# A change to a kernel

A Trainium2 kernel in raw Bass for eight cores. Each change is traced through the code before it is run; then its result is given, and at the end why.

## The inputs

From the reference program:

~~~python
kernel_name = 'mk_seq_preln_d1_jaxref_2048_41bc7e'
def setup_inputs(seed: int = 0):
    np.random.seed(seed)
    _w = jnp.asarray
    def _L0_attn_setup():
        import jax, jax.numpy as jnp
        import numpy as np
        B, S, DIM = (2, 2048, 2048)
        H, HD = (16, 128)
        WIN = 512
        ROPE_BASE = 10000.0
        INIT_STD = 0.02
        def _rope(x, cos, sin):
            x1 = x[..., 0::2]
            x2 = x[..., 1::2]
            c = cos[None, None]
            s = sin[None, None]
            r1 = x1 * c - x2 * s
            r2 = x1 * s + x2 * c
            return jnp.stack([r1, r2], axis=-1).reshape(x.shape)
        key = jax.random.key(seed)
        ks = jax.random.split(key, 5)
        x = jax.random.normal(ks[0], (B, S, DIM), dtype=jnp.float32)
        Wq = jax.random.normal(ks[1], (DIM, DIM), dtype=jnp.float32) * INIT_STD
        Wk = jax.random.normal(ks[2], (DIM, DIM), dtype=jnp.float32) * INIT_STD
        Wv = jax.random.normal(ks[3], (DIM, DIM), dtype=jnp.float32) * INIT_STD
        Wo = jax.random.normal(ks[4], (DIM, DIM), dtype=jnp.float32) * INIT_STD
        return {'x': x, 'Wq': Wq, 'Wk': Wk, 'Wv': Wv, 'Wo': Wo}
    _L0_attn_in = _L0_attn_setup()
    def _L0_ffn_setup():
        import jax, jax.numpy as jnp
        import numpy as np
        key = jax.random.key(seed)
        k1, k2, k3, k4, k5 = jax.random.split(key, 5)
        B, L, H, N = (2, 2048, 2048, 8192)
        x = jax.random.normal(k1, (B, L, H), dtype=jnp.float32)
        W0 = jax.random.normal(k2, (N, H), dtype=jnp.float32) * (1.0 / np.sqrt(H))
        bias0 = jax.random.normal(k3, (N,), dtype=jnp.float32) * 0.02
        W1 = jax.random.normal(k4, (H, N), dtype=jnp.float32) * (1.0 / np.sqrt(N))
        bias1 = jax.random.normal(k5, (H,), dtype=jnp.float32) * 0.02
        return {'x': x, 'W0': W0, 'bias0': bias0, 'W1': W1, 'bias1': bias1}
    _L0_ffn_in = _L0_ffn_setup()
    _d = {
        "L0_attn_x": _L0_attn_in["x"],
        "L0_attn_Wq": _L0_attn_in["Wq"],
        "L0_attn_Wk": _L0_attn_in["Wk"],
        "L0_attn_Wv": _L0_attn_in["Wv"],
        "L0_attn_Wo": _L0_attn_in["Wo"],
        "L0_ffn_W0": _L0_ffn_in["W0"],
        "L0_ffn_bias0": _L0_ffn_in["bias0"],
        "L0_ffn_W1": _L0_ffn_in["W1"],
        "L0_ffn_bias1": _L0_ffn_in["bias1"],
    }
    _x0 = _d["L0_attn_x"]
    _d["L0_attn_x"] = jax.random.normal(jax.random.fold_in(jax.random.key(seed), 1), (2, 8192, 2048), dtype=_x0.dtype)
    del _x0
    return _d
~~~

## The kernel

This version passes the check below. Parts that the changes do not touch are left out, as marked.

~~~python
import numpy as np
import ml_dtypes
from contextlib import ExitStack
import concourse.bass as bass
import concourse.mybir as mybir
from concourse.bass_utils import run_bass_kernel_spmd
F32 = mybir.dt.float32
BF16 = mybir.dt.bfloat16
U16 = mybir.dt.uint16
AF = mybir.ActivationFunctionType
OP = mybir.AluOpType
BF = ml_dtypes.bfloat16
B, S, D, H, HD, WIN = 2, 8192, 2048, 16, 128, 512
TOWN = 2048
CTX = TOWN + WIN
DFF = 8192
SCALE = float(HD) ** -0.5
NEGM = -1.0e9
EPS = 1e-5
NU = 8
NT1 = CTX // 128
NT2 = TOWN // 128
NPROJ = 28 * NU
NITEM = NPROJ + 4 * NT2
NSTEP = 32 * NU
NGRP = NSTEP // 4
WR1 = 8
WR2 = 5
NKC, NVC, NQC = 6, 6, 4
KB = 1024
def proj_items():
    items = []
    for u in range(NU):
        for b in range(5):
            items += [("K", u, b, 0), ("K", u, b, 1), ("V", u, b, 0), ("V", u, b, 1)]
            if b:
                items += [("Q", u, b, 0), ("Q", u, b, 1)]
    for t in range(NT2):
        items += [("Y", t, fc, 0) for fc in range(4)]
    return items
ITEMS = proj_items()
ITEM_AT = {it: k for k, it in enumerate(ITEMS)}
LAST_OF_BLOCK = {(u, b): max(k for k, it in enumerate(ITEMS[:NPROJ]) if it[1:3] == (u, b))
                 for u in range(NU) for b in range(5)}
ROPES = [k for k, it in enumerate(ITEMS) if it[0] in "KQ"]
ROPE_NO = {k: r for r, k in enumerate(ROPES)}
VS = [k for k, it in enumerate(ITEMS) if it[0] == "V"]
V_NO = {k: r for r, k in enumerate(VS)}
DREL = [k for k, it in enumerate(ITEMS) if it[0] != "V"]
DREL_NO = {k: r for r, k in enumerate(DREL)}
def step_of(i):
    u, r = divmod(i, 32)
    qb, r = divmod(r, 8)
    hh, qc = divmod(r, 4)
    return u, qb, hh, qc
def last_step(u, qb):
    return (u * 4 + qb) * 8 + 7
def step_slot(i):
    u, r = divmod(i, 32)
    if u == 0:
        pos = 23 + r * 23 / 32
    elif u == 1:
        pos = 46 + r * 6 / 8
    else:
        pos = 28 * u + 14 + r * 7 / 8
    return int(4 * pos)
def ln_slot(t):
    b, j = divmod(t, 4)
    return (2, 6, 10, 13)[j] if b == 1 else 16 + 24 * (b - 2) + 6 * j + 1
def plan():
    at = {}
    for i in range(NSTEP):
        h = step_slot(i)
        assert h not in at
        at[h] = i
    for d in range(4):
        at[step_slot(NSTEP - 1) + 4 * (d + 1)] = NSTEP + d
    lns = {ln_slot(t): t for t in range(4, NT1)}
    lds = {ln_slot(t) + 2: t for t in range(4, NT1)}
    ev = [("X", t) for t in range(4)]
    ev += [("LS", 0), ("LC", 0), ("X", 4), ("TB", 0), ("LS", 1), ("LT", 0), ("LC", 1), ("X", 5),
           ("LS", 2), ("LT", 1), ("LD", 0), ("LC", 2), ("X", 6), ("LS", 3), ("LT", 2), ("LD", 1),
           ("LC", 3), ("X", 7), ("LT", 3), ("LD", 2), ("LD", 3),
           ("LS", 4), ("LC", 4), ("X", 8), ("TB", 1), ("LS", 5)]
    blocks = {4 * LAST_OF_BLOCK[(u, b)] + 4: 5 * u + b for u in range(NU) for b in range(5)}
    turn = {}
    outs = {}
    lnr = {4 * (NPROJ + 4 * t + 4) + 1: t for t in range(NT2 - 1)}
    lnp = {4 * (NPROJ + 4 * t + 4) + 2 * j + 2: (t, j) for t in range(NT2 - 1) for j in range(4)}
    lt2 = []
    for h in range(4 * NITEM):
        k, q = divmod(h, 4)
        i = at.get(h)
        if q == 0 and k:
            ev.append(("RA", k - 1))
        if h in lds:
            ev.append(("LD", lds[h]))
        if i is not None:
            if i >= 7 and (i - 7) % 4 == 0:
                ev.append(("M", (i - 7) // 4))
            if i < NSTEP:
                ev.append(("S", i))
            if 1 <= i <= NSTEP:
                ev.append(("E", i - 1))
        if q == 0 and k >= 2 and ITEMS[k - 2][0] in "KQ":
            ev.append(("RD", k - 2))
        if q == 0 and k and ITEMS[k - 1][0] == "Y":
            ev.append(("RD", k - 1))
            if ITEMS[k - 1][2] == 3:
                ev.append(("LA", ITEMS[k - 1][1]))
        if i is not None:
            if 2 <= i <= NSTEP + 1:
                ev.append(("N", i - 2))
            if 3 <= i <= NSTEP + 2:
                turn[h + 1] = i - 3
            if i >= 7 and (i - 7) % 4 == 0:
                outs[h + 1] = (i - 7) // 4
        if h in lns:
            t = lns[h]
            ev.append(("LT", t))
            if t + 1 < NT1:
                ev.append(("LC", t + 1))
            if t + 2 < NT1:
                ev.append(("LS", t + 2))
            if t + 5 < NT1:
                ev.append(("X", t + 5))
            if t + 1 == NT1 - 1:
                ev.append(("MSK", 0))
        if h in blocks and blocks[h] + 2 < 5 * NU:
            ev.append(("TB", blocks[h] + 2))
        ev.append(("P", k, q))
        if h in turn:
            ev.append(("T", turn[h]))
        if h in outs:
            ev.append(("O", outs[h]))
        if h in lnr:
            ev.append(("LR", lnr[h]))
        if h in lnp:
            ev.append(("LP",) + lnp[h])
        if ITEMS[k][0] == "Y" and q == 3:
            w = k - NPROJ
            if w % 4 == 1 and w >= 5:
                lt2.append(("T2", (w - 5) // 4, 0))
            if w % 4 == 2 and w >= 6:
                lt2.append(("T2", (w - 6) // 4, 1))
        if lt2 and h not in turn and h - 1 not in turn:
            ev.append(lt2.pop(0))
    ev += lt2
    ev += [("RD", NITEM - 1), ("LA", NT2 - 1)] + [("LR", NT2 - 1)] + [("LP", NT2 - 1, j) for j in range(4)]
    ev += [("F1", 0, 0), ("T2", NT2 - 1, 0),
           ("F1", 0, 1), ("T2", NT2 - 1, 1)]
    ev += [("F1", 0, n) for n in range(2, 64)]
    ev += [("F2", 0, fc) for fc in range(4)]
    ev += [("F1", 1, n) for n in range(64)]
    ev += [("F2", 1, fc) for fc in range(4)]
    return ev
PLAN = plan()
T_USE = {}
for _e in PLAN:
    if _e[0] in ("T", "T2"):
        T_USE[_e] = len(T_USE)
def evicted(k):
    if ITEMS[k][0] == "V":
        return "sVev", V_NO[k] + 1
    return "sDrel", DREL_NO[k] + 1
def f2_order():
    order = [(t, n) for t in range(8) for n in range(8)]
    order += [(t, n) for n in range(8, 56) for t in range(8)]
    order += [(t, n) for t in range(8) for n in range(56, 64)]
    return order
F2_ORDER = f2_order()
def f2_piece_end(fc_no, q):
    if q >= 14:
        return "sF2", 8 * fc_no + 8
    return "sW1", 13 * fc_no + max(q, 1)
def ring2(j):
    half, r = divmod(j, 128)
    if r < 64:
        return half, "w0", r, 0
    return half, "w1", (r - 64) // 16, (r - 64) % 16
def ring2_end(j):
    half, kind, a, q = ring2(j)
    if kind == "w0":
        return "sF1", 64 * half + a + 1
    return f2_piece_end(4 * half + a, q)
def build_nc():
    nc = bass.Bass("TRN2", target_bir_lowering=False, dynamic_dma_scratch_size=16384)
    def dram_in(name, shape, dtype=F32):
        return nc.dram_tensor(name, shape, dtype, kind="ExternalInput").ap()
# ... lines 190 to 200 left out
    o_sp = nc.dram_tensor("o_sp", [4, 128, 8192], BF16, kind="Internal").ap()
    y_sp = nc.dram_tensor("y_sp", [TOWN, D], F32, kind="Internal").ap()
    l2_sp = nc.dram_tensor("l2_sp", [2, 128, 8, 2048], BF16, kind="Internal").ap()
    out = nc.dram_tensor("out", [TOWN, D], F32, kind="ExternalOutput").ap()
    base = (nc.sbuf_base + 63) // 64 * 64
    def sb(name, cols, dtype, kb):
        return nc.alloc_sbuf_tensor_at(name, [128, cols], dtype, offset=base + int(kb * KB))
    ln1T = [sb(f"ln1T{b}", 8192, BF16, 16 * b) for b in range(5)]
    wr = [sb(f"wr{j}", 2048, BF16, 80 + 4 * j) for j in range(WR1)]
# ... lines 210 to 235 left out
    idm = sb("idm_s", 128, BF16, 204)
# ... lines 237 to 248 left out
    with ctx:
        e = ctx.enter_context
        psA = e(nc.psum_tensor("psA", [128, 1024], F32))
        psB = e(nc.psum_tensor("psB", [128, 1024], F32))
        psS = e(nc.psum_tensor("psS", [128, 1024], F32))
        psTO = e(nc.psum_tensor("psTO", [128, 1024], F32))
        wide = [psA, psB, psS, psTO]
        psS16 = psS.bitcast(BF16)
        psT16 = psTO.bitcast(BF16)
        def bank(n):
            return wide[n // 2][:, (n % 2) * 512:(n % 2) * 512 + 512]
        names = (["sIdm", "sEps", "sB0", "sMsk", "sHal", "sHm", "sSt", "sAl", "sLn", "sLT", "sLda", "sLdb",
# ... lines 261 to 263 left out
                 + [f"sX{j}" for j in range(4)] + [f"sTab{j}" for j in range(2)]
                 + [f"sWr{j}" for j in range(WR1)] + [f"sWf{j}" for j in range(WR2)]
                 + [f"sWo{j}" for j in range(4)] + [f"sOst{j}" for j in range(2)]
                 + [f"sOT{j}" for j in range(2)] + [f"sXy{j}" for j in range(3)]
                 + [f"sYst{j}" for j in range(3)] + [f"sL2s{j}" for j in range(2)]
                 + [f"sYb{j}" for j in range(8)] + [f"sOut{j}" for j in range(8)])
        sem = {n: e(nc.semaphore(n)) for n in names}
        def chunk_end(u, b):
            return last_step(u, min(b, 3))
        with nc.Block() as blk:
            @blk.gpsimd
            def _(p):
                for j in range(6 * NU):
                    u, r = divmod(j, 6)
                    if 1 <= j <= 7:
                        p.wait_ge(sem["sSt"], (2, 3, 3, 5, 6, 14, 14)[j - 1])
                    if j >= WR1:
                        uo, ro = divmod(j - WR1, 6)
                        kind = ("K", "K", "V", "V", "Q", "Q")[ro]
                        which = (0, 1, 1, 1, 0, 1)[ro]
                        p.wait_ge(sem["sP"], ITEM_AT[(kind, uo, 4, which)] + 1)
                    p.dma_start(wr[j % WR1][:], wqkv[j, :, :]).then_inc(sem[f"sWr{j % WR1}"], 16)
                for fc in range(4):
                    p.wait_ge(sem["sP"], LAST_OF_BLOCK[(NU - 1, fc)] + 1)
                    for q in range(4):
                        p.dma_start(wo[fc][:, q * 2048:(q + 1) * 2048],
                                    wo_r[4 * fc + q, :, :]).then_inc(sem[f"sWo{fc}"], 16)
                p.wait_ge(sem["sO"], NGRP)
                for j in range(256):
                    half, kind, a, q = ring2(j)
                    if j < WR2:
                        p.wait_ge(sem["sP"], NPROJ + 24 + 8 * j)
                    else:
                        name, value = ring2_end(j - WR2)
                        p.wait_ge(sem[name], value)
                    src = w0_r[a, :, :] if kind == "w0" else w1_r[16 * a + q, :, :]
                    p.dma_start(wf[j % WR2][:], src).then_inc(sem[f"sWf{j % WR2}"], 16)
            @blk.sync
            def _(s):
                s.dma_start(idm[:], idm_in).then_inc(sem["sIdm"], 16)
                yload = [0]
                def ost_done(grp):
                    for j in range(2):
                        n = (grp - j) // 2 + 1
                        if n > 0:
                            s.wait_ge(sem[f"sOst{j}"], 16 * n)
                def load_yb(ei):
                    half, r = divmod(ei, 32)
                    fc, t = divmod(r, 8)
                    if ei >= 8:
                        s.wait_ge(sem[f"sOut{t}"], 16 * (ei // 8))
                    row = (half * 8 + t) * 128
                    s.dma_start(yb[t][:], y_sp[row:row + 128, fc * 512:(fc + 1) * 512]
                                ).then_inc(sem[f"sYb{t}"], 16)
                for ev in PLAN:
                    if ev[0] == "X":
                        t = ev[1]
                        if t >= 4:
                            s.wait_ge(sem["sLn"], t - 3)
                        s.dma_start(xb[t % 4][:], x_ctx[t * 128:(t + 1) * 128, :]
                                    ).then_inc(sem[f"sX{t % 4}"], 16)
                    elif ev[0] == "TB":
                        n = ev[1]
                        if n >= 2:
                            uo, bo = divmod(n - 2, 5)
                            lastk = max(k for k in ROPES if k <= LAST_OF_BLOCK[(uo, bo)])
                            s.wait_ge(sem["sKQ"], ROPE_NO[lastk] + 1)
                        s.dma_start(tab[n % 2][:], tab_in[n % 5, :, :]
                                    ).then_inc(sem[f"sTab{n % 2}"], 16)
                    elif ev[0] == "MSK":
                        s.wait_ge(sem["sLn"], NT1 - 1)
                        s.dma_start(msk[:], msk_in).then_inc(sem["sMsk"], 16)
                        s.dma_start(hal[:], hal_in).then_inc(sem["sHal"], 16)
# ... lines 337 to 348 left out
                    elif ev[0] == "P" and ev[2] == 0:
                        k = ev[1]
                        w = k - NPROJ
                        if w == -4:
                            s.wait_ge(sem["sP"], LAST_OF_BLOCK[(NU - 2, 4)] + 1)
                            s.dma_start(yt[0][:], x_ctx[WIN:WIN + 128, :]
                                        ).then_inc(sem["sXy0"], 16)
                        if w == -2:
                            s.wait_ge(sem["sP"], ITEM_AT[("K", NU - 1, 4, 1)] + 1)
                            s.dma_start(yt[1][:], x_ctx[WIN + 128:WIN + 256, :]
                                        ).then_inc(sem["sXy1"], 16)
                        if w == 1:
                            s.wait_ge(sem["sP"], NPROJ)
                            s.dma_start(yt[2][:], x_ctx[WIN + 256:WIN + 384, :]
                                        ).then_inc(sem["sXy2"], 16)
# ... lines 364 to 366 left out
                        if w == 18:
                            ost_done(4 * (8 * (NU - 1)) // 4 + 5)
                            s.wait_ge(sem["sP"], NPROJ + 16)
                            s.dma_start(oT[0][:], o_sp[2, :, :]).then_inc(sem["sOT0"], 16)
                        if w == 34:
                            ost_done(NGRP - 1)
                            s.wait_ge(sem["sP"], NPROJ + 32)
                            s.dma_start(oT[1][:], o_sp[3, :, :]).then_inc(sem["sOT1"], 16)
                        if w == 46:
# ... lines 376 to 397 left out
                    elif ev[0] == "F1":
                        if ev[1:] == (0, 60):
                            s.wait_ge(sem["sTc"], len(T_USE))
                            for j in range(3):
                                s.wait_ge(sem[f"sYst{j}"], 16 * ((NT2 - 1 - j) // 3 + 1))
# ... lines 403 to 418 left out
                        if 4 * half + fc < 7:
                            for t in range(8):
                                load_yb(32 * half + 8 * fc + 8 + t)
                for t in range(8):
                    s.wait_ge(sem[f"sOut{t}"], 16 * 8)
            @blk.tensor
            def _(tn):
                tn.wait_ge(sem["sIdm"], 16)
                for ev in PLAN:
                    if ev[0] == "LT":
                        t = ev[1]
                        tn.wait_ge(sem["sLn"], t + 1)
                        if t >= 2:
                            tn.wait_ge(sem["sLda"], t - 1)
                        if t >= 4:
                            tn.wait_ge(sem["sLdb"], t - 3)
                        pt = (psS16, psT16)[t % 2]
                        for ic in range(16):
                            ins = tn.transpose(pt[:, ic * 128:(ic + 1) * 128],
                                               lnb[t % 2][:, ic * 128:(ic + 1) * 128], idm[:])
                        ins.then_inc(sem["sLT"], 1)
                    elif ev[0] == "P":
                        k, q = ev[1:]
                        kind, u, b, x = ITEMS[k]
                        pb = bank(k % 4)
                        if q == 0:
                            if k >= 4:
                                name, value = evicted(k - 4)
                                tn.wait_ge(sem[name], value)
                            if kind in "KVQ":
                                if u == 0 and kind == "K" and x == 0:
                                    tn.wait_ge(sem["sLda"], 4 * (b + 1))
                                    tn.wait_ge(sem["sLdb"], 4 * b + 2)
                                if (kind == "K" and b == 0) or (kind == "Q" and b == 1):
                                    j = 6 * u + x + (4 if kind == "Q" else 0)
                                    tn.wait_ge(sem[f"sWr{j % WR1}"], 16 * (j // WR1 + 1))
                                if kind == "V" and b == 0 and x == 0:
                                    for j in (6 * u + 2, 6 * u + 3):
                                        tn.wait_ge(sem[f"sWr{j % WR1}"], 16 * (j // WR1 + 1))
                            else:
                                if u == 0:
                                    tn.wait_ge(sem[f"sWo{b}"], 64)
                                if u % 4 == 0 and b == 0:
                                    tn.wait_ge(sem[f"sOT{(u // 4) % 2}"], 16 * (u // 8 + 1))
                        if kind in "KQ":
                            w = wr[(6 * u + x + (4 if kind == "Q" else 0)) % WR1]
                            for i in range(4 * q, 4 * q + 4):
                                ins = tn.matmul(pb, w[:, i * 128:(i + 1) * 128],
                                                ln1T[b][:, i * 512:(i + 1) * 512],
                                                start=(i == 0), stop=(i == 15))
                        elif kind == "V":
                            half, i0 = q // 2, q % 2 * 8
                            tt = 2 * x + half
                            pv = pb[:, half * 256:half * 256 + 256]
                            w = wr[(6 * u + 2 + i0 // 8) % WR1]
                            for i in range(i0, i0 + 8):
                                ins = tn.matmul(pv, ln1T[b][:, i * 512 + tt * 128:
                                                            i * 512 + (tt + 1) * 128],
                                                w[:, (i % 8) * 256:(i % 8 + 1) * 256],
                                                start=(i == 0), stop=(i == 15))
                        else:
                            ob = oT[(u // 4) % 2]
                            for h in range(4 * q, 4 * q + 4):
                                ins = tn.matmul(pb, ob[:, h * 512 + (u % 4) * 128:
                                                       h * 512 + (u % 4 + 1) * 128],
                                                wo[b][:, h * 512:(h + 1) * 512],
                                                start=(h == 0), stop=(h == 15))
                        if q == 3:
                            ins.then_inc(sem["sP"], 1)
                    elif ev[0] == "S":
                        i = ev[1]
                        u, qb, hh, qc = step_of(i)
                        if hh == 0 and qc == 0:
                            lastk = ITEM_AT[("Q", u, qb + 1, 1)]
                            tn.wait_ge(sem["sKQ"], ROPE_NO[lastk] + 1)
                        if i:
                            tn.wait_ge(sem["sTtr"], i)
                        else:
                            tn.wait_ge(sem["sLda"], NT1)
                            tn.wait_ge(sem["sLdb"], NT1 - 2)
                        qt = qc_[(4 * u + qb) % NQC][:, hh * 512 + qc * 128:hh * 512 + (qc + 1) * 128]
                        k0 = kc[(5 * u + qb) % NKC]
                        k1 = kc[(5 * u + qb + 1) % NKC]
                        n0 = 512 - qc * 128
                        cuts = sorted({0, n0, 512, 640})
                        for lo, hi in zip(cuts[:-1], cuts[1:]):
                            kt, c0 = (k0, hh * 512 + qc * 128) if lo < n0 else (k1, hh * 512 - n0)
                            ins = tn.matmul(psS[:, lo:hi], qt, kt[:, c0 + lo:c0 + hi],
                                            start=True, stop=True)
                        ins.then_inc(sem["sS"], 1)
                    elif ev[0] == "T":
                        i = ev[1]
# ... lines 511 to 514 left out
                        for j in range(4):
                            ins = tn.transpose(psT16[:, j * 128:(j + 1) * 128],
                                               pex[i % 4][:, j * 128:(j + 1) * 128], idm[:])
                        ins.then_inc(sem["sT"], 1)
                    elif ev[0] == "O":
                        gi = ev[1]
                        u, qb, hh, _q = step_of(4 * gi)
                        tn.wait_ge(sem["sTri"], gi + 1)
                        tn.wait_ge(sem["sVev"], V_NO[ITEM_AT[("V", u, qb + 1, 1)]] + 1)
                        if gi:
                            tn.wait_ge(sem["sOe"], gi)
                        for n, jc in enumerate((3, 4, 0, 1, 2, 5, 6, 7)):
# ... lines 527 to 536 left out
                            ins = tn.matmul(psTO[:, 512 + lo * 128:512 + (hi + 1) * 128], vt, src,
                                            start=(n == 0), stop=(n == 7))
                        ins.then_inc(sem["sO"], 1)
                    elif ev[0] == "T2":
                        t, r = ev[1:]
# ... lines 542 to 544 left out
                        for jj in range(8):
                            ic = 8 * r + jj
                            ins = tn.transpose(psT16[:, jj * 128:(jj + 1) * 128],
                                               ln2b[t % 2][:, ic * 128:(ic + 1) * 128], idm[:])
                        ins.then_inc(sem["sT"], 1)
                    elif ev[0] == "F1":
                        half, n = ev[1:]
# ... lines 552 to 565 left out
                        for i in range(16):
                            for c in range(2):
                                ins = tn.matmul(pp[:, c * 512:(c + 1) * 512],
                                                wf[j % WR2][:, i * 128:(i + 1) * 128],
                                                lv[:, 4 * c:4 * c + 4, i, :],
                                                start=(i == 0), stop=(i == 15))
                        ins.then_inc(sem["sF1"], 1)
                    elif ev[0] == "F2":
                        half, fc = ev[1:]
# ... lines 575 to 577 left out
                        for t, n in F2_ORDER:
# ... lines 579 to 600 left out
                            if n == 63:
                                ins.then_inc(sem["sF2"], 1)
                            elif t == 7 and n % 4 == 3 and 7 <= n < 56:
                                ins.then_inc(sem["sW1"], 1)
            @blk.scalar
            def _(sc):
                al = [0]
                sc.wait_ge(sem["sEps"], 1)
                sc.activation(rstdl[:, 3:4], eps_t[:], AF.Ln, bias=eps_t[:])
                def rstd_chain(t, done):
                    j = t % 4
                    sc.wait_ge(sem[done[0]], done[1])
                    sc.activation(rstdl[:, j:j + 1], aggr[:, 2 * j + 1:2 * j + 2], AF.Ln,
                                  bias=eps_t[:]).then_inc(sem["sAl"], 1)
                    al[0] += 1
                    sc.wait_ge(sem["sAl"], al[0])
                    sc.activation(rstd[:, j:j + 1], rstdl[:, j:j + 1], AF.Exp,
                                  scale=-0.5).then_inc(sem["sAl"], 1)
                    al[0] += 1
                    sc.wait_ge(sem["sAl"], al[0])
                    sc.activation(nmr[:, j:j + 1], nmean[:, j:j + 1], AF.Identity,
                                  scale=rstd[:, j:j + 1]).then_inc(sem["sAl"], 1)
                    al[0] += 1
                def normalise(t, dst, src):
                    j = t % 4
                    return sc.activation(dst, src, AF.Identity, scale=rstd[:, j:j + 1],
                                         bias=nmr[:, j:j + 1])
                for ev in PLAN:
                    if ev[0] == "LC":
                        t = ev[1]
                        rstd_chain(t, ("sSt", t + 1))
                        sc.wait_ge(sem["sAl"], al[0])
                        if t >= 2:
                            sc.wait_ge(sem["sLT"], t - 1)
                        normalise(t, lnb[t % 2][:], xb[t % 4][:]).then_inc(sem["sLn"], 1)
                    elif ev[0] == "LD":
                        t = ev[1]
                        sc.wait_ge(sem["sLT"], t + 1)
                        dst = ln1T[t // 4][:].rearrange("p (i s) -> p i s", i=16)[
                            :, 8:16, (t % 4) * 128:(t % 4 + 1) * 128]
                        pt = (psS16, psT16)[t % 2]
                        if t >= 2:
                            sc.copy(dst, pt[:, 1024:2048].rearrange("p (i s) -> p i s", i=8)
                                    ).then_inc(sem["sLdb"], 1)
                    elif ev[0] == "RA":
                        k = ev[1]
                        kind, u, b, x = ITEMS[k]
                        pb = bank(k % 4)
                        if kind == "Y":
                            continue
                        sc.wait_ge(sem["sP"], k + 1)
                        if kind in "KQ":
                            r = ROPE_NO[k]
                            if r >= 2:
                                sc.wait_ge(sem["sRp"], r - 1)
                            pr = wide[(k % 4) // 2]
                            c0 = (k % 2) * 512
                            sc.copy(e2[r % 2][0:64, :], pr[64:128, c0:c0 + 512])
                            sc.copy(e2[r % 2][64:128, :], pr[0:64, c0:c0 + 512]
                                    ).then_inc(sem["sE2"], 1)
                        else:
                            c = 5 * u + b
                            if c >= NVC:
                                uo, bo = divmod(c - NVC, 5)
                                sc.wait_ge(sem["sO"], chunk_end(uo, bo) // 4 + 1)
                            sc.copy(vc[c % NVC][:, x * 512:(x + 1) * 512], pb
# ... lines 667 to 684 left out
                    elif ev[0] == "O":
                        gi = ev[1]
                        sc.wait_ge(sem["sO"], gi + 1)
                        if gi >= 2:
                            sc.wait_ge(sem[f"sOst{gi % 2}"], 16 * (gi // 2))
                        sc.copy(ost[gi % 2][:], psTO[:, 512:1024]).then_inc(sem["sOe"], 1)
                    elif ev[0] == "LR":
                        t = ev[1]
# ... lines 693 to 696 left out
                        sc.wait_ge(sem["sAl"], nmr_at)
# ... lines 698 to 714 left out
            def _(v):
                v.memset(eps_t[:], EPS).then_inc(sem["sEps"], 1)
                nst = [0]
                for ev in PLAN:
                    if ev[0] == "LS":
# ... lines 720 to 723 left out
                        for q in range(4):
                            ins = v.bn_stats(stats[:, so + 6 * q:so + 6 * q + 6],
                                             xb[j][:, q * 512:(q + 1) * 512])
                        ins.then_inc(sem["sRec"], 1)
                        nst[0] += 1
                        v.wait_ge(sem["sRec"], nst[0])
                        v.bn_aggr(aggr[:, 2 * j:2 * j + 2], stats[:, so:so + 24]
                                  ).then_inc(sem["sRec"], 1)
                        nst[0] += 1
                        v.wait_ge(sem["sRec"], nst[0])
                        v.tensor_scalar(nmean[:, j:j + 1], aggr[:, 2 * j:2 * j + 1], -1.0, None,
                                        OP.mult).then_inc(sem["sSt"], 1)
                    elif ev[0] == "LD":
                        t = ev[1]
                        ni = 16 if t < 2 else 8
                        v.wait_ge(sem["sLT"], t + 1)
                        dst = ln1T[t // 4][:].rearrange("p (i s) -> p i s", i=16)[
                            :, 0:ni, (t % 4) * 128:(t % 4 + 1) * 128]
                        pt = (psS16, psT16)[t % 2]
                        v.tensor_copy(dst, pt[:, 0:ni * 128].rearrange("p (i s) -> p i s", i=ni)
                                      ).then_inc(sem["sLda"], 1)
                    elif ev[0] == "RD":
                        k = ev[1]
                        kind, u, b, x = ITEMS[k]
                        pb = bank(k % 4)
                        if kind in "KQ":
                            r = ROPE_NO[k]
                            n = 5 * u + b
# ... lines 752 to 771 left out
                        elif kind == "Y":
                            t, fc = u, b
                            j = t % 3
                            if fc == 0:
                                v.wait_ge(sem[f"sXy{j}"], 16 * (t // 3 + 1))
                            v.wait_ge(sem["sP"], k + 1)
                            yc = yt[j][:, fc * 512:(fc + 1) * 512]
                            v.tensor_tensor(yc, pb, yc, OP.add).then_inc(sem["sDrel"], 1)
                            v.wait_ge(sem["sDrel"], DREL_NO[k] + 1)
                            so = (t % 2) * 24
# ... lines 782 to 789 left out
                                  ).then_inc(sem["sRec"], 1)
                        nst[0] += 1
                        v.wait_ge(sem["sRec"], nst[0])
                        v.tensor_scalar(nmean[:, j:j + 1], aggr[:, 2 * j:2 * j + 1], -1.0, None,
                                        OP.mult).then_inc(sem["sYs"], 1)
                    elif ev[0] == "S":
                        i = ev[1]
                        u, qb, hh, qc = step_of(i)
                        if i == 0:
                            v.wait_ge(sem["sMsk"], 16)
                            v.wait_ge(sem["sHal"], 16)
                            v.wait_ge(sem["sLn"], NT1)
                        if i >= 2:
                            v.wait_ge(sem["sE"], i - 1)
# ... lines 804 to 809 left out
                        v.copy_predicated(psS[:, 0:128], msk[:, 0:128].bitcast(U16),
                                          psS[:, 512:640]).then_inc(sem["sMka"], 1)
                        v.wait_ge(sem["sMka"], i + 1)
                        v.tensor_scalar(sneg[i % 2][:], psS[:, 0:512], -SCALE, 3.0e38,
# ... lines 814 to 828 left out
                        v.reciprocal(rec[:, c:c + 1], sums[:, c:c + 1]).then_inc(sem["sRec"], 1)
                        nst[0] += 1
                        v.wait_ge(sem["sRec"], nst[0])
# ... lines 832 to 855 left out
    return nc
def _host_prep(inputs):
    x = np.asarray(inputs["L0_attn_x"], dtype=np.float32)
    wq = np.asarray(inputs["L0_attn_Wq"], dtype=np.float32)
# ... lines 860 to 866 left out
    perm = np.concatenate([
        h * HD + np.concatenate([np.arange(0, HD, 2), np.arange(1, HD, 2)])
        for h in range(H)])
    def by_head(w):
        return w.T[:, perm].reshape(16, 128, H, HD).transpose(2, 1, 0, 3).reshape(NU, 2, 128, 2048)
    wv_r = wv.T.reshape(2, 8, 128, NU, 256).transpose(3, 0, 2, 1, 4).reshape(NU, 2, 128, 2048)
# ... lines 873 to 882 left out
    idm = np.eye(128, dtype=BF)
    p = np.arange(128)[:, None]
    w = np.arange(128)[None, :]
    msk = np.ascontiguousarray(np.concatenate([w <= p, p > w, p <= w], axis=1).astype(BF))
    def per_core_inputs(core):
        q = core % 4
        b = core // 4
# ... lines 890 to 908 left out
    return [per_core_inputs(c) for c in range(8)]
def kernel(**inputs):
    in_maps = _host_prep(inputs)
    nc = build_nc()
    res = run_bass_kernel_spmd(nc, in_maps, core_ids=list(range(8)))
    x = np.asarray(inputs["L0_attn_x"])
    full = np.empty((B, S, D), dtype=np.float32)
    for c in range(8):
        b, q = c // 4, c % 4
        full[b, q * TOWN:(q + 1) * TOWN, :] = res.results[c]["out"]
    return full
~~~

## The check

Each version is built for the chip and then run in the instruction-level simulator with its race detector on. The run must end, and the outputs must be finite and agree with the reference within bounds. A version can fail by a data race, a semaphore race, a deadlock, NaN or inf, wrong values, a read of memory that it has not written, or a refusal by the build. The simulator fills memory that was never written with NaN and refuses most reads of bytes that still belong to an earlier tile.

## Change 1, to the kernel above

~~~diff
--- before.py
+++ after.py
@@ -64,9 +64,48 @@
     else:
         pos = 28 * u + 14 + r * 7 / 8
     return int(4 * pos)
-def ln_slot(t):
-    b, j = divmod(t, 4)
-    return (2, 6, 10, 13)[j] if b == 1 else 16 + 24 * (b - 2) + 6 * j + 1
+def tiles_of_block(b, turns):
+    k0, k1, v0 = (ITEM_AT[(kind, 0, b, x)] for kind, x in (("K", 0), ("K", 1), ("V", 0)))
+    ev = []
+    for j in range(4):
+        ev += [("P", k0, j), ("P", k1, j)] + turns[j]
+        ev += [("P", v0 + j // 2, 2 * (j % 2)), ("P", v0 + j // 2, 2 * (j % 2) + 1)]
+        if j == 1:
+            ev.append(("RA", v0))
+    return ev
+def prologue():
+    def p(k, qs=range(4)):
+        return [("P", k, q) for q in qs]
+    def turn(t):
+        ev = [("LT", t), ("LD", t)]
+        if t + 1 < NT1:
+            ev.append(("LC", t + 1))
+        if t + 2 < NT1:
+            ev.append(("LS", t + 2))
+        return ev
+    ev = [("X", t) for t in range(4)] + [("TB", 0)] + [("X", t) for t in range(4, 8)]
+    ev += [("TB", 1), ("X", 8), ("X", 9), ("TB", 2)] + [("X", t) for t in range(10, 14)]
+    ev += [("TB", 3)] + [("X", t) for t in range(14, 18)] + [("TB", 4), ("X", 18), ("X", 19),
+                                                            ("MSK", 0)]
+    ev += [("LS", 0), ("LC", 0), ("LS", 1), ("LT", 0), ("WU", 20, 1), ("LC", 1), ("LD", 0),
+           ("LS", 2), ("LT", 1), ("WU", 28, 2), ("LC", 2), ("LD", 1), ("LS", 3), ("LT", 2),
+           ("WU", 28, 3), ("LC", 3), ("LD", 2), ("LT", 3), ("LD", 3)]
+    ev += p(0) + [("RA", 0)] + p(1) + [("RA", 1), ("RD", 0)]
+    ev += p(2, (0, 1)) + p(3, (0, 1)) + [("RD", 1), ("LS", 4)] + p(2, (2, 3)) + [("RA", 2)]
+    ev += [("LC", 4), ("LS", 5)] + p(3, (2, 3)) + [("RA", 3), ("WU", 44, 4)] + turn(4)
+    ev += tiles_of_block(1, [[("WU", 8, 5)] + turn(5), [("WU", 8, 6)] + turn(6),
+                             [("WU", 8, 7), ("LT", 7), ("LD", 7)], []])
+    ev += [("RA", 4), ("RD", 4), ("RA", 5), ("RD", 5), ("LC", 8), ("LS", 9), ("RA", 7)]
+    ev += p(8) + turn(8) + [("RA", 8)] + p(9) + [("RD", 8), ("RA", 9), ("RD", 9)]
+    ev += tiles_of_block(2, [turn(9), turn(10), turn(11), turn(12)])
+    ev += [("RA", 10), ("RD", 10), ("RA", 11), ("RD", 11), ("RA", 13)]
+    ev += p(14) + [("RA", 14)] + p(15, (0,)) + turn(13) + p(15, (1, 2, 3))
+    ev += [("RD", 14), ("RA", 15), ("RD", 15)]
+    ev += tiles_of_block(3, [turn(14), turn(15), turn(16), turn(17)])
+    ev += [("RA", 16), ("RD", 16), ("RA", 17), ("RD", 17), ("RA", 19)]
+    ev += p(20, (0, 1)) + turn(18) + p(20, (2, 3)) + [("RA", 20)] + p(21, (0,)) + turn(19)
+    ev += p(21, (1, 2, 3))
+    return ev
 def plan():
     at = {}
     for i in range(NSTEP):
@@ -75,26 +114,18 @@
         at[h] = i
     for d in range(4):
         at[step_slot(NSTEP - 1) + 4 * (d + 1)] = NSTEP + d
-    lns = {ln_slot(t): t for t in range(4, NT1)}
-    lds = {ln_slot(t) + 2: t for t in range(4, NT1)}
-    ev = [("X", t) for t in range(4)]
-    ev += [("LS", 0), ("LC", 0), ("X", 4), ("TB", 0), ("LS", 1), ("LT", 0), ("LC", 1), ("X", 5),
-           ("LS", 2), ("LT", 1), ("LD", 0), ("LC", 2), ("X", 6), ("LS", 3), ("LT", 2), ("LD", 1),
-           ("LC", 3), ("X", 7), ("LT", 3), ("LD", 2), ("LD", 3),
-           ("LS", 4), ("LC", 4), ("X", 8), ("TB", 1), ("LS", 5)]
+    ev = prologue()
     blocks = {4 * LAST_OF_BLOCK[(u, b)] + 4: 5 * u + b for u in range(NU) for b in range(5)}
     turn = {}
     outs = {}
     lnr = {4 * (NPROJ + 4 * t + 4) + 1: t for t in range(NT2 - 1)}
     lnp = {4 * (NPROJ + 4 * t + 4) + 2 * j + 2: (t, j) for t in range(NT2 - 1) for j in range(4)}
     lt2 = []
-    for h in range(4 * NITEM):
+    for h in range(88, 4 * NITEM):
         k, q = divmod(h, 4)
         i = at.get(h)
         if q == 0 and k:
             ev.append(("RA", k - 1))
-        if h in lds:
-            ev.append(("LD", lds[h]))
         if i is not None:
             if i >= 7 and (i - 7) % 4 == 0:
                 ev.append(("M", (i - 7) // 4))
@@ -115,17 +146,6 @@
                 turn[h + 1] = i - 3
             if i >= 7 and (i - 7) % 4 == 0:
                 outs[h + 1] = (i - 7) // 4
-        if h in lns:
-            t = lns[h]
-            ev.append(("LT", t))
-            if t + 1 < NT1:
-                ev.append(("LC", t + 1))
-            if t + 2 < NT1:
-                ev.append(("LS", t + 2))
-            if t + 5 < NT1:
-                ev.append(("X", t + 5))
-            if t + 1 == NT1 - 1:
-                ev.append(("MSK", 0))
         if h in blocks and blocks[h] + 2 < 5 * NU:
             ev.append(("TB", blocks[h] + 2))
         ev.append(("P", k, q))
@@ -156,9 +176,12 @@
     return ev
 PLAN = plan()
 T_USE = {}
+P_DONE = {}
 for _e in PLAN:
     if _e[0] in ("T", "T2"):
         T_USE[_e] = len(T_USE)
+    if _e[0] == "P" and _e[2] == 3:
+        P_DONE[_e[1]] = len(P_DONE) + 1
 def evicted(k):
     if ITEMS[k][0] == "V":
         return "sVev", V_NO[k] + 1
@@ -275,8 +298,12 @@
             def _(p):
                 for j in range(6 * NU):
                     u, r = divmod(j, 6)
-                    if 1 <= j <= 7:
-                        p.wait_ge(sem["sSt"], (2, 3, 3, 5, 6, 14, 14)[j - 1])
+                    if j == 0:
+                        p.wait_ge(sem["sX2"], 16)
+                    if j == 4:
+                        p.wait_ge(sem["sX2"], 32)
+                    if j in (6, 7):
+                        p.wait_ge(sem["sSt"], 12 + j)
                     if j >= WR1:
                         uo, ro = divmod(j - WR1, 6)
                         kind = ("K", "K", "V", "V", "Q", "Q")[ro]
@@ -320,6 +347,8 @@
                         t = ev[1]
                         if t >= 4:
                             s.wait_ge(sem["sLn"], t - 3)
+                        if t in (4, 8):
+                            s.wait_ge(sem[f"sWr{t // 2}"], 16)
                         s.dma_start(xb[t % 4][:], x_ctx[t * 128:(t + 1) * 128, :]
                                     ).then_inc(sem[f"sX{t % 4}"], 16)
                     elif ev[0] == "TB":
@@ -425,13 +454,20 @@
             def _(tn):
                 tn.wait_ge(sem["sIdm"], 16)
                 for ev in PLAN:
-                    if ev[0] == "LT":
+                    if ev[0] == "WU":
+                        t = ev[2]
+                        if t >= 2:
+                            tn.wait_ge(sem["sLda"], t - 1)
+                        for _j in range(ev[1]):
+                            tn.matmul((psS, psTO)[t % 2][:, 0:128], idm[:], idm[:],
+                                      start=True, stop=True)
+                    elif ev[0] == "LT":
                         t = ev[1]
                         tn.wait_ge(sem["sLn"], t + 1)
                         if t >= 2:
                             tn.wait_ge(sem["sLda"], t - 1)
-                        if t >= 4:
-                            tn.wait_ge(sem["sLdb"], t - 3)
+                        if t >= 10:
+                            tn.wait_ge(sem["sLdb"], t - 9)
                         pt = (psS16, psT16)[t % 2]
                         for ic in range(16):
                             ins = tn.transpose(pt[:, ic * 128:(ic + 1) * 128],
@@ -441,33 +477,49 @@
                         k, q = ev[1:]
                         kind, u, b, x = ITEMS[k]
                         pb = bank(k % 4)
+                        by_tile = u == 0 and 1 <= b <= 3 and kind in "KV"
+                        if by_tile and kind == "K" and x == 0:
+                            t = 4 * b + q
+                            tn.wait_ge(sem["sLda"], t + 1)
+                            if t >= 8:
+                                tn.wait_ge(sem["sLdb"], t - 7)
+                        if kind == "V" and u == 0 and b == 0 and q == 2 and x == 0:
+                            tn.wait_ge(sem["sWr3"], 16)
                         if q == 0:
                             if k >= 4:
                                 name, value = evicted(k - 4)
                                 tn.wait_ge(sem[name], value)
                             if kind in "KVQ":
-                                if u == 0 and kind == "K" and x == 0:
+                                if u == 0 and kind == "K" and x == 0 and not by_tile:
                                     tn.wait_ge(sem["sLda"], 4 * (b + 1))
-                                    tn.wait_ge(sem["sLdb"], 4 * b + 2)
+                                    if b:
+                                        tn.wait_ge(sem["sLdb"], 4 * b - 4)
                                 if (kind == "K" and b == 0) or (kind == "Q" and b == 1):
                                     j = 6 * u + x + (4 if kind == "Q" else 0)
                                     tn.wait_ge(sem[f"sWr{j % WR1}"], 16 * (j // WR1 + 1))
                                 if kind == "V" and b == 0 and x == 0:
-                                    for j in (6 * u + 2, 6 * u + 3):
+                                    for j in (6 * u + 2, 6 * u + 3)[:2 if u else 1]:
                                         tn.wait_ge(sem[f"sWr{j % WR1}"], 16 * (j // WR1 + 1))
                             else:
                                 if u == 0:
                                     tn.wait_ge(sem[f"sWo{b}"], 64)
                                 if u % 4 == 0 and b == 0:
                                     tn.wait_ge(sem[f"sOT{(u // 4) % 2}"], 16 * (u // 8 + 1))
-                        if kind in "KQ":
+                        if kind == "K" and by_tile:
+                            w = wr[x]
+                            for i in range(16):
+                                ins = tn.matmul(pb[:, q * 128:(q + 1) * 128],
+                                                w[:, i * 128:(i + 1) * 128],
+                                                ln1T[b][:, i * 512 + q * 128:i * 512 + (q + 1) * 128],
+                                                start=(i == 0), stop=(i == 15))
+                        elif kind in "KQ":
                             w = wr[(6 * u + x + (4 if kind == "Q" else 0)) % WR1]
                             for i in range(4 * q, 4 * q + 4):
                                 ins = tn.matmul(pb, w[:, i * 128:(i + 1) * 128],
                                                 ln1T[b][:, i * 512:(i + 1) * 512],
                                                 start=(i == 0), stop=(i == 15))
                         elif kind == "V":
-                            half, i0 = q // 2, q % 2 * 8
+                            half, i0 = (q % 2, q // 2 * 8) if u == b == 0 else (q // 2, q % 2 * 8)
                             tt = 2 * x + half
                             pv = pb[:, half * 256:half * 256 + 256]
                             w = wr[(6 * u + 2 + i0 // 8) % WR1]
@@ -475,7 +527,8 @@
                                 ins = tn.matmul(pv, ln1T[b][:, i * 512 + tt * 128:
                                                             i * 512 + (tt + 1) * 128],
                                                 w[:, (i % 8) * 256:(i % 8 + 1) * 256],
-                                                start=(i == 0), stop=(i == 15))
+                                                start=(i == 0 and (half == 0 or u + b > 0)),
+                                                stop=(i == 15 and (half == 1 or u + b > 0)))
                         else:
                             ob = oT[(u // 4) % 2]
                             for h in range(4 * q, 4 * q + 4):
@@ -495,7 +548,7 @@
                             tn.wait_ge(sem["sTtr"], i)
                         else:
                             tn.wait_ge(sem["sLda"], NT1)
-                            tn.wait_ge(sem["sLdb"], NT1 - 2)
+                            tn.wait_ge(sem["sLdb"], NT1 - 8)
                         qt = qc_[(4 * u + qb) % NQC][:, hh * 512 + qc * 128:hh * 512 + (qc + 1) * 128]
                         k0 = kc[(5 * u + qb) % NKC]
                         k1 = kc[(5 * u + qb + 1) % NKC]
@@ -635,20 +688,21 @@
                         normalise(t, lnb[t % 2][:], xb[t % 4][:]).then_inc(sem["sLn"], 1)
                     elif ev[0] == "LD":
                         t = ev[1]
+                        if t < 8:
+                            continue
                         sc.wait_ge(sem["sLT"], t + 1)
                         dst = ln1T[t // 4][:].rearrange("p (i s) -> p i s", i=16)[
                             :, 8:16, (t % 4) * 128:(t % 4 + 1) * 128]
                         pt = (psS16, psT16)[t % 2]
-                        if t >= 2:
-                            sc.copy(dst, pt[:, 1024:2048].rearrange("p (i s) -> p i s", i=8)
-                                    ).then_inc(sem["sLdb"], 1)
+                        sc.copy(dst, pt[:, 1024:2048].rearrange("p (i s) -> p i s", i=8)
+                                ).then_inc(sem["sLdb"], 1)
                     elif ev[0] == "RA":
                         k = ev[1]
                         kind, u, b, x = ITEMS[k]
                         pb = bank(k % 4)
                         if kind == "Y":
                             continue
-                        sc.wait_ge(sem["sP"], k + 1)
+                        sc.wait_ge(sem["sP"], P_DONE[k])
                         if kind in "KQ":
                             r = ROPE_NO[k]
                             if r >= 2:
@@ -735,7 +789,7 @@
                                         OP.mult).then_inc(sem["sSt"], 1)
                     elif ev[0] == "LD":
                         t = ev[1]
-                        ni = 16 if t < 2 else 8
+                        ni = 16 if t < 8 else 8
                         v.wait_ge(sem["sLT"], t + 1)
                         dst = ln1T[t // 4][:].rearrange("p (i s) -> p i s", i=16)[
                             :, 0:ni, (t % 4) * 128:(t % 4 + 1) * 128]
~~~

### Trace

1. The hunks in order.
- `ln_slot` goes. `tiles_of_block` and `prologue` replace the first 88 slots (items 0 to 21).
- `plan` starts at `range(88, 4 * NITEM)` and drops `lns`/`lds`.
- `P_DONE` records the completion rank of each item.
- gpsimd: `wr` loads are gated by `sX2` and `sSt`. sync: `X` 4 and 8 also wait on `sWr2` and `sWr4`.
- tensor: new `WU` matmuls into `psS`/`psTO`, new `sLdb` thresholds, K per tile for u=0 and b 1..3, V of block 0 in a new order with changed start/stop.
- scalar: `LD` only from tile 8, and RA waits on `P_DONE[k]`. vector: `ni = 16` for t<8.

2. Is every event still present once? `LS` 0..5 are explicit and `turn(4)`..`turn(17)` give 6..19; turn 7 is replaced by bare LT/LD 7, and `LC` 8, `LS` 9 come by hand. `LC` 0..4 are explicit, then 5..19. `LT`/`LD` 0..19 are complete. RA 0..20 and RD up to 17, plus 8, 9, 14 and 15, are in the prologue except RD 20. The loop at h=88 (k=22) adds RA 21 and RD 20, and k=23 adds RD 21. RD 18 and 19 are V items and need none. The first step slot is 4*23 = 92, so no step is lost.

3. Do the table loads survive? `blocks` at h=88 holds block 3, giving TB 5. The prologue holds TB 0..4. The set is whole.

4. Do the `sLdb` counts match? Scalar increments once for tile t>=8, to t-7. LT t reuses the bank pair of tile t-2, so it needs t-9, as `if t >= 10: ... t - 9` asks; LT 8 and 9 follow tiles 6 and 7, drained by vector alone under `sLda >= t-1`. K by tile: t=8 needs 1, t=15 needs 8, matching `t - 7`. Block 4 asks 4*4-4 = 12, and tiles 8..19 are 12. S 0 asks NT1-8 = 12. All equal.

5. Do scalar and vector collide in `LD`? `pt` spans two banks in bf16: columns 0..1023 are the first, 1024..2047 the second. For t>=8 vector takes 8*128 = 1024 columns and scalar the rest. For t<8 scalar continues past. Banks stay separate.

6. `WU` writes 128 fp32 columns of the pair that LT of the same t will use. WU 1 goes to `psTO` before anything lives there. WU 2 waits `sLda >= 1`, so tile 0 has left `psS`; WU 4 waits 3 (tile 2); WU 7 waits 6 (tile 5, `psTO`). The transposes then overwrite; per the Trainium skill's TensorE page matmuls complete in program order, and its PSUM page says transposes of 2-byte elements overwrite whatever the flags. `idm` was loaded under `sIdm`. Both operands are bf16 SBUF and the output is PSUM, which is legal.

7. V in block 0: P(2,0) is half 0, i 0..7, with start at i=0. P(2,1) is half 1, i 0..7, with no start. Would half 1 add to stale data? The start clears the bits of the whole bank, so half 1's first write overwrites its own 256 columns, and the second passes (q=2, q=3) accumulate. Had half 1 started too, half 0's bits would have been lost; `half == 0 or u + b > 0` prevents it. Item 3 is in another bank, with its own start. Stop lies only on half 1; the PSUM page says the last flag has no effect on hardware.

8. Weights for it: q 0 and 1 use `wr[2]`, q 2 and 3 use `wr[3]`. `[:2 if u else 1]` waits for `sWr2` at q=0, and P(2,2) waits `sWr3`. P(3,0..1) reads only `wr[2]`; P(3,2) follows P(2,2) on the queue. Covered.

9. K by tile: q writes columns q*128.. with all 16 contraction steps and its own start. Clearing bits of the other finished columns keeps their data. Rows `i*512 + q*128` match tile 4b+q. V of j uses `2*x + half` = j. At j=0 of block 1, t=4 is ready from turn 4; at j=1, t=5 from the turn at j=0; at j=3, t=7 from j=2. Blocks 2 and 3 have their first tiles (8 and 12) transposed beforehand.

10. Completion order in block 1 is 6, 4, 5, 7, so `P_DONE` is 5, 6, 7, 8. RA uses these. Would the old k+1 survive somewhere harmful? gpsimd j=8 waits item 22 + 1 = 23, and every item below 22 has finished by then. Later thresholds lie in the ordered part. The start of RD for K/Q is left out. Its reads of the bank and of `e2` must follow the ACT reads of the same bank and the ACT writes of `e2`, which finish with `sE2`; an ACT/DVE overlap in one bank would already collide. That `sE2` increment follows RA's `P_DONE` wait. The hidden lines themselves stay unread.

11. Bank reuse: `evicted(k-4)`. V evictions on scalar run 2, 3, 6, 7, 12, 13, 18, 19, matching `V_NO`. RD runs 0, 1, 4, 5, 8, 9, 10, 11, 14, 15, 16, 17, 20, 21, matching `DREL_NO`. P 7 first appears at j=2 of block 1, after RA 3; P 11 after RA 7; P 12 after RD 8; P 16 after RA 12 (inside block 2 at j=1); P 22 after RA 18. None waits on a later event.

12. Could sync stall? Its order is X0..3, TB0, X4..7, TB1, X8, X9, TB2, X10..13, TB3, X14..17, TB4, X18, X19, MSK. X4 needs `sWr2`, issued after `sX2 >= 16` from X2. wr 4 needs `sX2 >= 32` from X6, which needs `sLn` 3; X8 then waits `sWr4`. TB2 needs `sKQ` 2: RD 1, which needs only tiles 0..3. TB3 needs `sKQ` 6, RD 9: before it the plan asks at most LS 10, and X13 is already past. TB4 needs RD 15: LS 15 at most, X17 past. MSK needs `sLn` 19 after X19. No cycle.

13. gpsimd j=6 and 7 wait `sSt` 18 and 19. Statistics up to tile 19 need no unit-1 weight, since u=0 uses `wr` 0..5. It is met.

14. Are the new waits ambiguous? X6 is issued only after `sLn >= 3`, which implies X2 landed; X10 only after `sLn >= 7`, which implies X6 landed. Values 16 and 32 of `sX2` have single sources. `sWr2` and `sWr4` rise again only for j=10 and 12, far later.

15. `P_DONE` is filled from `PLAN` before the engine bodies run, and `ITEM_AT` precedes `tiles_of_block`. Other engines have no branch for `WU` in the printed lines.

16. Weighing: no count, bank or order fails. The riskiest new access is half 1 of block 0's V accumulating in a bank without its own start, closed by the start at `half == 0` issued first on the in-order queue. What is left is the unseen RD head, which its `e2` dependency should cover. The forecast is a pass.

Verdict before the run: it passes the check (chance of passing: 87 in 100).

### Result

The version passed the check.

## Why change 1 passed

A near version failed with a data race:

~~~text
RaceCondition: Single-core race (core 0)
WRITE(aggr_194) without proper synchronization with prior op READ(aggr_194) which is Activation instruction #45, but this WRITE is only synchronized with Activation instructions through #39.
Prior Instruction I-20947 : ACT Activation out=[dt.float32@rstdl_196_set:[[4, 128], [1, 1]]] in=[dt.float32@aggr_194_set+1:[[8, 128], [1, 1]], dt.float32@eps_t_192_set:[[1, 128], [1, 1]], 1, 0] func=ActivationFunctionType.Ln  update:S[sAl]++1
Current Instruction I-24006 : DVE BNStatsAggregate out=[dt.float32@aggr_194_set:[[8, 128], [1, 2]]] in=[dt.float32@stats_193_set:[[48, 128], [1, 24]]]  update:S[sRec]++1
~~~

From that version to this one:

~~~diff
--- before.py
+++ after.py
@@ -95,5 +95,5 @@
     ev += [("LC", 4), ("LS", 5)] + p(3, (2, 3)) + [("RA", 3), ("WU", 44, 4)] + turn(4)
     ev += tiles_of_block(1, [[("WU", 8, 5)] + turn(5), [("WU", 8, 6)] + turn(6),
-                             [("WU", 8, 7), ("LT", 7), ("LD", 7), ("LS", 8)], []])
+                             [("WU", 8, 7), ("LT", 7), ("LD", 7)], []])
     ev += [("RA", 4), ("RD", 4), ("RA", 5), ("RD", 5), ("LC", 8), ("LS", 9), ("RA", 7)]
     ev += p(8) + turn(8) + [("RA", 8)] + p(9) + [("RD", 8), ("RA", 9), ("RD", 9)]
~~~

The fragile place is the hand-written LS sequence in `prologue()`, which has to give each tile exactly once. `turn(6)` already adds `("LS", 8)` through `t + 2`. Tile 7 has no full turn, so only `LC` 8 and `LS` 9 come by hand.

The near version added a second `("LS", 8)` after `("LD", 7)`. The first one had already raised `sSt` to 9, which lets `rstd_chain(8, ...)` run its Ln on `aggr` slot 0. The second ran `bn_aggr` into the same slot with nothing behind that read.

The message fits. Counting Activations from the initial Ln as #1, with each `sc.copy` as one, LC 7's normalise is #39 and LC 8's Ln is #45. Vector's last tie to scalar before the duplicate is LD 7's `sLT >= 8`, and LT 7 follows `sLn >= 8`, which is #39. That the current instruction is the duplicate is likely; the message names only the buffer and the slot.

In the passing version each LS t from 6 on follows an LD on vector. LS 6, 7 and 8 follow LD 4, 5 and 6, and LS 9 follows LD 7. Through LT, LD t-2 implies `sLn >= t-1`, which is past the scalar reads of tile t-4 in the same slot. The rule, from the message and the code, is that a slot's write must be ordered after its previous reader on the other engine.

On a chip. No chip run of this version is shown, and a pass in the simulator leaves that open.

The trace in hindsight. The forecast was right. Step 2 decided it: it listed LS 6..19 from the turns, with `LS` 9 by hand, so each tile's statistics occur once. The trace never asked what orders `bn_aggr` after scalar's earlier Ln on the same `aggr` slot, which is the risk the near version exposed. The result settles, for the checker, the doubt in steps 10 and 16 about the left-out head of RD, and the bank-wide start in step 7. Step 10 rested partly on those unseen lines.

To carry over. When a schedule mixes a helper that emits look-ahead events with hand-written ones, list every index and check that each occurs exactly once; then, for each reused statistics slot, find the wait that puts the new write after the other engine's last read.
